# A change to a kernel

A Trainium2 kernel in raw Bass. Each change is traced through the code before it is run; then its result is given, and at the end why.

## The inputs

From the reference program:

~~~python
kernel_name = 'mk_xattn_ffn_d1_seqx_r4_38bf6c'
~~~

The reference program's inputs, by name, type and shape:

~~~text
x: float32 [4, 1024, 256]
ctx_1024: float32 [4, 154, 256]
L0_xattn_Wq: float32 [256, 256]
L0_xattn_Wk: float32 [256, 256]
L0_xattn_Wv: float32 [256, 256]
L0_xattn_Wp: float32 [256, 256]
L0_xattn_bp: float32 [256]
L0_xattn_ln_g: float32 [16]
L0_xattn_ln_b: float32 [16]
L0_ffn_W_gate_router: float32 [256, 8]
L0_ffn_expert_bias: float32 [8]
L0_ffn_Wg: float32 [8, 256, 192]
L0_ffn_Wu: float32 [8, 256, 192]
L0_ffn_Wd: float32 [8, 192, 256]
L0_ffn_Wg_s: float32 [256, 192]
L0_ffn_Wu_s: float32 [256, 192]
L0_ffn_Wd_s: float32 [192, 256]
~~~

## The kernel

This version passes the check below. Parts that the changes do not touch are left out, as marked.

~~~python
from contextlib import ExitStack
import concourse.bass as bass
from concourse import mybir
from concourse.bass import ds
import numpy as np
F32 = mybir.dt.float32
F16 = mybir.dt.float16
I32 = mybir.dt.int32
ALU = mybir.AluOpType
ACT = mybir.ActivationFunctionType
AX = mybir.AxisListType.X
P = 128
B, N, D = 4, 1024, 256
M, H, HD = 154, 16, 16
KC = D // P
GH = 4
G = H // GH
GW = GH * HD
KT = B + 1
R_ = M - P
CH = GH + 1
TT = 2
QH = 512
NB = B * N // QH
UNITS = NB * G
PIECES = B * N // (TT * P)
EARLY = 3
LATE = PIECES - 2
TILES = B * N // P
E, F = 8, 192
FC = 2
FP = F // FC
SLOTS = 2 * TILES + E
ROW = D + 2
# ... lines 35 to 44 stand in the diff
    body(0)
    with eng.Fori(1, tiles // 4 - 1) as a:
        body(a)
# ... lines 48 to 54 stand in the diff
        def sb(name, shape, dt=F32):
            return ctx.enter_context(nc.sbuf_tensor(name, shape, dt))
        def ps(name, shape, dt=F32):
            return ctx.enter_context(nc.psum_tensor(name, shape, dt))
        def sem(name):
            return ctx.enter_context(nc.semaphore(name))
        def views(memory, *shapes):
            at, out_ = 0, []
            for shape in shapes:
                n_ = int(np.prod(shape))
                v_ = memory[:, at:at + n_]
                if len(shape) == 2:
                    v_ = v_.rearrange("p (a b) -> p a b", a=shape[0])
                if len(shape) == 3:
                    v_ = v_.rearrange("p (a b c) -> p a b c", a=shape[0], b=shape[1])
                out_.append(v_)
                at += n_
            return out_
# ... lines 73 to 84 left out
        XR = sb("XR", [P, TILES, ROW])
        LG = sb("LG", [P, TILES, E])
        X2T = sb("X2T", [P, 2, TT * D])
        experts = sb("experts", [P, KC * E * 2 * F + FC * E * D])
        attn = sb("attn", [P, 2 * CH * QH + 3 * G * QH // 2])
        scores_in = sb("scores_in", [P, 2 * G * KT * P // 2 + 2 * B * G * P // 2])
        VS = sb("VS", [P, B, H, 2 * HD])
# ... lines 92 to 98 left out
        OTT = sb("OTT", [P, 2, KC, QH])
        rec = sb("rec", [P, QH])
# ... lines 101 to 107 stand in the diff
        nq = sb("nq", [P, TT, G, GH, HD])
        qs = sb("qs", [P, TT, G, GH, 2, HD], F16)
# ... lines 110 to 122 left out
        khat_f, ktmp_f, kbias_f, khl_f, cen, wq_raw, wkv_sb, kss, kln, kr, gco = views(
            scr, (KT * D,), (KT * D,), (KT * D,), (2 * KT * D,), (KC, D), (KC, D), (KC, 2 * D), (KT * H,), (KT * H,), (KT * H,), (4, HD))
        khat, ktmp, kbias = (a.rearrange("p (r d) -> p r d", d=HD) for a in (khat_f, ktmp_f, kbias_f))
# ... lines 126 to 140 stand in the diff
                "p (k q) d -> p k (q d)", k=4))
        bankS = ps("bankS", [P, GH, 512])
        bankV = ps("bankV", [P, 512])
        bankD = ps("bankD", [P, 512])
        bankQ = ps("bankQ", [P, 512])
        bankR = ps("bankR", [P, 512])
# ... lines 147 to 185 left out
        sq_ready = sem("sq_ready")
        qv_ready = sem("qv_ready")
        qr_ready = sem("qr_ready")
        qs_ready = sem("qs_ready")
# ... lines 190 to 194 left out
        s_ready = sem("s_ready")
        exp_done = sem("exp_done")
        pv_ready = sem("pv_ready")
# ... lines 198 to 202 left out
        o_done = sem("o_done")
        x2_ready = sem("x2_ready")
        x2t_ready = sem("x2t_ready")
        x2t_sb = sem("x2t_sb")
# ... lines 207 to 214 stand in the diff
        w_in = sem("w_in")
        lx_st = sem("lx_st")
        r_exp = sem("r_exp")
        r_tot = sem("r_tot")
        r_sum = sem("r_sum")
        routed = sem("routed")
        scat = [sem(f"scat{i}") for i in range(4)]
        kinds_ = ("s", "e")
        l_y, l_ov, l_ln, l_or, l_x2, l_xt, l_xs, l_lg, l_done = (
            sem("l_" + n_) for n_ in ("y", "ov", "ln", "or", "x2", "xt", "xs", "lg", "done"))
        f_ld = {k: [sem(f"{k}_ld{i}") for i in range(2)] for k in kinds_}
        f_xt, f_xc, f_gu, f_si, f_h, f_ht, f_hc, f_y, f_yd = (
# ... lines 227 to 233 left out
        def gate_bank(k):
            return bankS[:, k % 2, :]
        def down_bank(k):
            return bankS[:, 2 + k % 2, 0:D]
# ... lines 238 to 247 stand in the diff
        key_bank = bankS[:, 0:3, :].rearrange("p b n -> p (b n)")[:, 0:KT * D]
        value_bank = [bankS[:, 3, :], bankV[:, :], bankD[:, :]]
# ... lines 250 to 252 left out
        def _(sp):
            for k in range(KC):
                sp.dma_start(wkv_sb[:, k], wkv[k * P:(k + 1) * P]).then_inc(kv_in, 16)
            for dst, src in ((cen, centre), (wq_raw, wq)):
                sp.dma_start(dst, src.rearrange("(k p) n -> p k n", p=P)).then_inc(wq_in, 16)
            for k in range(KC):
                sp.dma_start(c_x[:, k, 0:KT * P], ctxT[k * P:(k + 1) * P, 0:KT * P]).then_inc(kx_in, 16)
            for dst, src in ((gb[:, 0, :], ln_g.partition_broadcast(P)), (gb[:, 1, :], ln_b.partition_broadcast(P)),
                             (own_sb[:], own), (id16[:], ident16)):
                sp.dma_start(dst, src).then_inc(g_in, 16)
            sp.dma_start(X1[:, 0:EARLY * TT, :], x_t[:, 0:EARLY * TT]).then_inc(x_rows[0], 16)
            for k in range(KC):
                sp.dma_start(c_x[:, k, KT * P:], ctxT[k * P:(k + 1) * P, KT * P:]).then_inc(v_in, 16)
            for dst, src in ((bp_sb[:], bp.partition_broadcast(P)), (id32[:], ident), (wp_sb[:], wp.rearrange("(k p) n -> p k n", p=P)),
                             (wr_sb[:], wr.rearrange("(k p) n -> p k n", p=P))):
# ... lines 268 to 274 stand in the diff
                sp.wait_ge(x2t_sb, m + 1)
                sp.dma_start(x2_cols[m], X2T[:, m % 2, :]).then_inc(x2t_st[m % 2], 16)
# ... lines 277 to 280 left out
            sp.wait_ge(kt_rd, len(halves))
            for k in range(KC):
# ... lines 283 to 323 stand in the diff
            y_t = y_rows.rearrange("(k t p) d -> p k t d", k=2, p=P)
            for c in range(TILES // CT):
# ... lines 326 to 329 left out
            sp.wait_ge(s_out, 16 * (TILES // CT))
        @block.gpsimd
        def _(pool):
# ... lines 333 to 367 left out
            for j in range(GH):
                rows = slice(32 * j, 32 * j + 32)
                if j >= 1:
                    pool.wait_ge(kr_set, j)
                pool.tensor_copy(KR[rows, :, :, :, 32 * j:32 * j + 32].rearrange("p l g b r -> p (l g) b r"),
                                 KT_[rows, :, :, B * P:].rearrange("p l g (b r) -> p (l g) b r", b=B)).then_inc(kr_set, 1)
            def biased(m):
                pool.wait_ge(qv_ready, m + 1)
                pool.tensor_tensor(X1[:, TT * m:TT * m + TT], X1[:, TT * m:TT * m + TT],
                                   bp_sb[:, :].unsqueeze(1).to_broadcast([P, TT, D]), ALU.add).then_inc(bias_done, 1)
            pool.wait_ge(kr_set, GH)
# ... lines 379 to 397 stand in the diff
                                        y_out[:, i % 4], None, bounds_check=2 * B * N - 1, oob_is_err=False).then_inc(y_st[i % 4], 16)
        @block.scalar
        def _(act):
            act.preload_act_table_set("natural_log_exp_and_others")
# ... lines 402 to 409 stand in the diff
                    act.wait_ge(qs_ready, n - 1)
                act.activation(qln[:, n % 2], qss[:, n % 2], ACT.Ln).then_inc(act_q, 1)
                act.wait_ge(act_q, n + 1)
                act.activation(qr[:, n % 2], qln[:, n % 2], ACT.Exp, scale=-0.5).then_inc(qr_ready, 1)
            def columns_out(n):
                act.wait_ge(qt_ready, n + 1)
                act.activation(qT[:, (n // 2) % 3, :, 256 * (n % 2):256 * (n % 2) + 256],
                               q_bank(n).bitcast(F16).rearrange("p (g t) -> p g t", g=G), ACT.Copy).then_inc(q_done, 1)
# ... lines 418 to 421 left out
            def value_rows(b2):
                act.wait_ge(v_rd, b2 + 1)
                act.wait_ge(v_zero, 1)
                src = value_bank[b2 % 3].rearrange("p (b h a d) -> p b h a d", b=2, a=2, d=HD)
                dst = VS[:, 2 * b2:2 * b2 + 2].rearrange("p b (h a) d -> p b h a d", a=2)
# ... lines 427 to 459 left out
            def exps(u, chunks):
# ... lines 461 to 466 left out
                for c in chunks:
                    act.wait_ge(s_ready, 2 * u + (1 if c < GH else 2))
                    act.activation(Pb[:, u % 2, c, :], bankS[:, c % GH, :], ACT.Exp,
                                   bias=bias[:, b, GH * g + c:GH * g + c + 1] if c < GH else biasR[:, b, g:g + 1]).then_inc(exp_done, 1)
            def out_root(m):
# ... lines 472 to 474 left out
                act.activation(orr[:, :], oln[:, :], ACT.Exp, scale=-0.5).then_inc(or_ready, 1)
            def out_columns(m):
                act.wait_ge(x2t_ready, m + 1)
# ... lines 478 to 483 stand in the diff
                    if g % 2 == 0:
                        m = 2 * n - 3 + g // 2
# ... lines 486 to 491 left out
                        if pc < PIECES:
                            square(pc)
                    else:
# ... lines 495 to 500 stand in the diff
            out_root(LATE - 1)
            out_columns(LATE - 1)
            for k, m in enumerate(late):
                act.wait_ge(l_ov, k + 1)
# ... lines 505 to 518 stand in the diff
                    act.activation(x_col[:, 2 * h:2 * h + 2], row_bank(h).rearrange("p (t c) -> p t c", t=2), ACT.Copy) \
                        .then_inc(f_xc["e"], 1)
            def ffn(kind, tiles):
                def gates(a):
                    for k in range(4):
                        act.wait_ge(f_gu[kind], 4 * a + (k + 1))
                        if not isinstance(a, int) or a >= 1:
                            act.wait_ge(f_h[kind], 4 * a + (k - 3))
# ... lines 527 to 537 stand in the diff
        @block.tensor
        def _(pe):
# ... lines 540 to 544 left out
            def turn_two(bank, rows):
                for t in range(TT):
                    for k in range(KC):
                        last = pe.transpose(bank[:, (t * KC + k) * P:(t * KC + k + 1) * P], rows[:, t, k * P:(k + 1) * P], id32[:, :])
                return last
            def values(b2):
                if b2 >= 3:
                    pe.wait_ge(v_rows, 2)
                for b in range(2):
                    for k in range(KC):
                        at = (2 * b2 + b + (1 if b2 >= 2 else 0)) * P
# ... lines 556 to 617 left out
            def scores(u):
# ... lines 619 to 629 left out
                for hl in range(2):
                    for j in range(GH):
                        rows = slice(32 * j, 32 * j + 32)
# ... lines 633 to 644 left out
            def weighted(u):
# ... lines 646 to 650 left out
                at = [(GW * (u % 2) + 32 * c, GW * (1 - u % 2) + 32 * c) for c in range(2)]
# ... lines 652 to 661 left out
                last.then_inc(pv_ready, 1)
# ... lines 663 to 666 left out
            def logits(bank, columns):
                return times_two(bank, E, lambda t, k: columns[:, (t * KC + k) * P:(t * KC + k + 1) * P], wr_sb)
            def turned_out(m):
                pe.wait_ge(x2_ready, m + 1)
                turn_two(bankR, XR[:, TT * m:TT * m + TT]).then_inc(x2t_ready, 1)
# ... lines 672 to 677 stand in the diff
                    scores(u)
# ... lines 679 to 681 left out
                    if g % 2 == 0:
# ... lines 683 to 685 left out
                        if pc < PIECES:
# ... lines 687 to 720 stand in the diff
                last.then_inc(f_xt["e"], 1)
            def ffn(kind, tiles):
                def four(a):
                    def up(k, e_):
                        if k % 2 == 0:
                            if kind == "e":
                                pe.wait_ge(f_xc["e"], 2 * a + (k // 2 + 1))
                            else:
                                pe.wait_ge(f_ld["s"][k // 2], 16 * a + 16)
# ... lines 730 to 761 left out
                    down(2, e_[2])
# ... lines 763 to 777 stand in the diff
            def link(ins):
                link_n[0] += 1
                ins.then_inc(pre, 1)
                dve.wait_ge(pre, link_n[0])
# ... lines 782 to 805 left out
            def stats(t0, tiles):
# ... lines 807 to 812 left out
                link(dve.tensor_scalar(qeps[:, 0:tiles], xmv[:, 0:tiles, 1], EPS, EPS, ALU.add, ALU.mult))
            def spreads(n, at):
# ... lines 815 to 821 stand in the diff
                last.then_inc(qv_ready, 1)
            def queries(n):
                dve.wait_ge(qr_ready, n + 1)
                if n >= 1:
                    dve.wait_ge(qs_ready, n)
# ... lines 827 to 897 left out
            def added(m):
# ... lines 899 to 908 left out
                dve.tensor_scalar(omv[:, :, 1], omv[:, :, 1], EPS, None, ALU.add).then_inc(ov_ready, 1)
            def out_rows(m):
# ... lines 911 to 924 stand in the diff
                    if g % 2 == 0:
# ... lines 926 to 932 left out
                        if pc < PIECES:
# ... lines 934 to 948 stand in the diff
                xr = X1[:, TT * m:TT * m + TT]
                link(dve.tensor_tensor(xr, xr, late_bank[k].rearrange("p (t d) -> p t d", t=TT), ALU.add))
# ... lines 951 to 955 left out
                link(last)
# ... lines 957 to 964 stand in the diff
                last.then_inc(l_x2, 1)
            for k, m in enumerate(late):
# ... lines 967 to 1036 stand in the diff
                    aside(dve)
                    dve.scalar_tensor_tensor(out=dest[:, ds(4 * a + 2 * h, 2)], in0=dest_f[:, h], scalar=float(B * N),
                                             in1=x_row[:, 2 * h:2 * h + 2, D], op0=ALU.mult, op1=ALU.add).then_inc(e_dst, 1)
            def ffn(kind, tiles):
                def four(a):
                    def inner(k):
                        dve.wait_ge(f_si[kind], 4 * a + (k + 1))
                        if k >= 2 or not isinstance(a, int) or a >= 1:
                            dve.wait_ge(f_ht[kind], 4 * a + (k - 1))
                        dve.tensor_tensor(h_in[:, k % 2], act_g[:, k], gate_bank(k)[:, F:2 * F], ALU.mult).then_inc(f_h[kind], 1)
                    def columns(k):
                        dve.wait_ge(f_ht[kind], 4 * a + (k + 1))
                        aside(dve)
                        dve.tensor_copy(h_col[0:FP, k], (bankQ, bankR)[k % 2][0:FP, 0:D]).then_inc(f_hc[kind], 1)
                    def result(k):
                        dve.wait_ge(f_y[kind], 4 * a + (k + 1))
                        if kind == "s":
                            aside(dve)
                            xt = X1[:, ds(4 * a + k, 1), :].rearrange("p o d -> p (o d)")
                            dve.tensor_tensor(xt, xt, down_bank(k), ALU.add).then_inc(f_yd["s"], 1)
                        else:
                            if not isinstance(a, int) or a >= 1:
                                dve.wait_ge(y_st[k], 16 * a)
                            aside(dve)
                            dve.tensor_copy(y_out[:, k], down_bank(k)).then_inc(f_yd["e"], 1)
                    inner(0)
                    inner(1)
                    columns(0)
                    inner(2)
                    columns(1)
                    result(0)
                    inner(3)
                    columns(2)
                    result(1)
                    columns(3)
                    result(2)
# ... lines 1073 to 1083 stand in the diff
                    for t in range(CT):
                        tile = c * CT + t
# ... lines 1086 to 1092 left out
def kernel(**inputs):
# ... lines 1094 to 1102 left out
    a["ctxT"] = np.ascontiguousarray(np.concatenate([c[:, :, :P].reshape(D, B * P), rest.reshape(D, P), np.tile(rest, (1, 1, GH)).reshape(D, B * P)], axis=1))
# ... lines 1104 to 1119 left out
    a["wd_s"] = g["L0_ffn_Wd_s"]
    a["e_bias"] = g["L0_ffn_expert_bias"]
# ... lines 1122 to 1127 stand in the diff
    a["fill_c"][:, D] = NOWHERE
    nc = _bacc.Bacc("TRN2", target_bir_lowering=False, num_devices=1)
# ... lines 1130 to 1136 stand in the diff
~~~

## The check

Each version is built for the chip and then run in the instruction-level simulator with its race detector on. The run must end, and the outputs must be finite and agree with the reference within bounds. A version can fail by a data race, a semaphore race, a deadlock, NaN or inf, wrong values, a read of memory that it has not written, or a refusal by the build. The simulator fills memory that was never written with NaN and refuses most reads of bytes that still belong to an earlier tile.

## Change 1, to the kernel above

~~~diff
--- before.py
+++ after.py
@@ -35,10 +35,15 @@
 SCALE = 8.0 / HD
 EPS = 1e-5
 GUARD = 64.0
-SORTED = SLOTS * P
 NOWHERE = 1 << 15
+QUADS = TILES // 4
+PARTS = 4
+PT = TILES // PARTS
+PP = PIECES // PARTS
+REGION = B * N
+NOROW = E * REGION
+ROWS = NOROW + P
 BIG = 1e30
-FILLS = 12
 CT = 4
 CS = 4
 def quads(eng, tiles, body):
@@ -48,7 +53,7 @@
     body(tiles // 4 - 1)
 def more(a, tiles):
     return not (isinstance(a, int) and a == tiles // 4 - 1)
-def build(nc, x, xT, ctxT, wq, wkv, wp, bp, ln_g, ln_b, centre, ident, ident16, own, wr, wgu, wd, wgu_s, wd_s, e_bias, tri_c, rev_c, tok_c, tst_c, fill_c,
+def build(nc, x, xT, ctxT, wq, wkv, wp, bp, ln_g, ln_b, centre, ident, ident16, own, wr, wgu, wd, wgu_s, wd_s, e_bias, tri_c, rev_c, reg_c, tok_c, tst_c, fill_c,
           x2_cols, sorted_rows, y_rows, out):
     ctx = ExitStack()
     with ctx:
@@ -101,7 +106,7 @@
         xstat = sb("xstat", [P, EARLY * TT, 6])
         xmv = sb("xmv", [P, EARLY * TT, 2])
         qeps = sb("qeps", [P, EARLY * TT])
-        sq = sb("sq", [P, 2, TT * D])
+        route = sb("route", [P, 2 * P + 3 * E + TILES + 9 * PT * E + 8 * PT + 3 * E + 2 * PT + 4 * TILES])
         qss = sb("qss", [P, 2, TT * H])
         qln = sb("qln", [P, 2, TT * H])
         qr = sb("qr", [P, 2, TT * H])
@@ -126,15 +131,17 @@
         khl = khl_f.bitcast(F16).rearrange("p (l t h a d) -> p l t h a d", l=2, t=KT, h=H, a=2)
         c_x, = views(XR[:, :, :].rearrange("p t r -> p (t r)"), (KC, (KT + B) * P))
         early_x = [x_in[:, 0], x_in[:, 1], OTT[:, 0].rearrange("p k t -> p (k t)")[:, 0:KC * TT * P].rearrange("p (k t) -> p k t", k=KC)]
-        empty = XR[:, TILES - 1, :]
         wgu_sb, wd_sb = views(experts[:, :], (KC, E, 2 * F), (FC, E, D))
         ya, = views(experts[:, :], (CS, 2 * CT, D))
-        (tri, ones, ebias, rev, tokens, tstart, ex, sc, sbias, cand, oh1, oh2, cum_a, cum_b, slot, small, etf, wts, pos_f, etile, pos,
-         wide, dest_f, dest) = views(attn[:, :], (P,), (P,), (E,), (E,), (TILES,), (SLOTS,), *[(TILES, E)] * 9, (16, TILES), (SLOTS,), (2, TILES),
-                                     (2, TILES), (SLOTS,), (2, TILES), (SLOTS, E), (2, 2), (SLOTS,))
+        (tri, ones, ebias, rev, region, tokens, ex, sc, sbias, cand, oh1, oh2, cum_a, cum_b, slot, small, carry, total, base, pos_f, pos, wts) = views(
+            route[:, :], (P,), (P,), (E,), (E,), (E,), (TILES,), *[(PT, E)] * 9, (8, PT), (E,), (E,), (E,), (2, PT), (2, TILES), (2, TILES))
+        pos = pos.bitcast(I32)
+        (tstart, wide, etf, etile, behind, rowt, dest_f, dest, zero, count, padded, sums, spare, spare_at) = views(
+            attn[:, :], (SLOTS,), (SLOTS, E), (SLOTS,), (SLOTS,), (SLOTS,), (SLOTS,), (2, 2), (SLOTS,), (ROW,), (2, E), (E,), (2, E), (2, E), (E,))
         etile = etile.bitcast(I32)
-        pos = pos.bitcast(I32)
+        rowt = rowt.bitcast(I32)
         dest = dest.bitcast(I32)
+        spare_at = spare_at.bitcast(I32)
         x_col, act_g, h_in, h_col = views(scores_in[:, :], (4, D), (4, F), (2, F), (4, D))
         x_row, y_out = views(VS[:, :, :, :].rearrange("p b h d -> p (b h d)"), (4, ROW), (4, D)) if False else (
             views(VS[:, :, :, :].rearrange("p b h d -> p (b h d)"), (4, ROW))[0], VR[:, :, :, :].rearrange("p b g d -> p (b g) d").rearrange(
@@ -207,8 +214,10 @@
         lg_ready = sem("lg_ready")
         x2t_st = [sem("x2t_st0"), sem("x2t_st1")]
         s_out = sem("s_out")
-        filled = sem("filled")
-        fill_in = sem("fill_in")
+        nowhere_set = sem("nowhere_set")
+        t_in = sem("t_in")
+        placed = sem("placed")
+        spares = sem("spares")
         aside_n = {e_.engine: sem(f"aside{n_}") for n_, e_ in enumerate((nc.sync, nc.scalar, nc.vector))}
         r_in = sem("r_in")
         ws_in = sem("ws_in")
@@ -238,10 +247,11 @@
         def row_bank(h):
             return (bankV[:, :], bankD[:, :])[h]
         late = range(LATE, PIECES)
-        late_bank = [bankS[:, 0, :], bankS[:, 1, :]]
+        late_bank = [bankV[:, :], bankD[:, :]]
         block = ctx.enter_context(nc.Block())
         def aside(eng):
             eng.sem_inc(aside_n[eng.engine], 1)
+        squares = lambda n: X2T[:, n, :] if n < 2 else nq[:, :, :, :, :].rearrange("p t g j d -> p (t g j d)")
         q_bank = lambda n: bankR[:, :] if n == 1 else bankQ[:, :]
         halves = [(hl, g) for hl in range(2) for g in range(G)]
         turn_bank = [bankS[:, 3, :], bankV[:, :], bankD[:, :]]
@@ -268,7 +278,10 @@
                 sp.dma_start(dst, src).then_inc(c_in, 16)
             for b, (t0, t1) in enumerate(((EARLY * TT, 16), (16, TILES))):
                 sp.dma_start(X1[:, t0:t1, :], x_t[:, t0:t1]).then_inc(x_rows[b + 1], 16)
-            sp.dma_start(empty, fill_c).then_inc(fill_in, 16)
+            for dst, src in ((tri, tri_c[0]), (ones, tri_c[1]), (ebias, e_bias.partition_broadcast(P)), (rev, rev_c), (region, reg_c), (carry, reg_c),
+                             (tokens, tok_c)):
+                sp.dma_start(dst, src).then_inc(r_in, 16)
+            sp.dma_start(sorted_rows[E * REGION // P], fill_c).then_inc(nowhere_set, 16)
             for dst, src in ((wgus_sb[:], wgu_s.rearrange("(k p) f -> p k f", p=P)), (wds_sb[0:FP], wd_s.rearrange("(k p) d -> p k d", p=FP))):
                 sp.dma_start(dst, src).then_inc(ws_in, 16)
             def store(m):
@@ -283,41 +296,41 @@
                 sp.dma_start(wgu_sb[:, k], wgu[k * P:(k + 1) * P]).then_inc(w_in, 16)
             for k in range(FC):
                 sp.dma_start(wd_sb[0:FP, k], wd[k * FP:(k + 1) * FP]).then_inc(w_in, 16)
-            sp.wait_ge(fill_in, 16)
             for m in range(LATE):
                 store(m)
-                if m < FILLS:
-                    few = SLOTS // FILLS
-                    sp.dma_start(sorted_rows[few * m:few * (m + 1)].rearrange("s p r -> p s r"),
-                                 empty.unsqueeze(1).to_broadcast([P, few, ROW])).then_inc(filled, 16)
+            def load_shared(a):
+                for h in range(2):
+                    if a >= 1:
+                        sp.wait_ge(f_gu["s"], 4 * a + (2 * h - 2))
+                    if a < QUADS - 1:
+                        sp.wait_ge(x2t_st[h], 16 * (a + 1))
+                    sp.dma_start(x_col[:, 2 * h:2 * h + 2], x2_cols[2 * a + h].rearrange("p (t c) -> p t c", t=2)).then_inc(f_ld["s"][h], 16)
+            sp.wait_ge(s_ready, 2 * UNITS)
+            load_shared(0)
             sp.wait_ge(pv_ready, UNITS)
-            for dst, src in ((tri, tri_c[0]), (ones, tri_c[1]), (ebias, e_bias.partition_broadcast(P)), (rev, rev_c), (tokens, tok_c),
-                             (tstart, tst_c)):
-                sp.dma_start(dst, src).then_inc(r_in, 16)
+            for dst, src in ((tstart, tst_c), (zero, fill_c)):
+                sp.dma_start(dst, src).then_inc(t_in, 16)
+            load_shared(1)
             for k, m in enumerate(late):
                 sp.wait_ge(l_xs, k + 1)
                 sp.dma_start(x2_cols[m], X2T[:, k, :]).then_inc(lx_st, 16)
-            for p in range(2):
-                sp.wait_ge(x2t_st[p], 16 * (LATE // 2))
+            for a in range(2, QUADS - 1):
+                load_shared(a)
             sp.wait_ge(lx_st, 16 * len(late))
-            def load_shared(a):
-                for h in range(2):
-                    if not isinstance(a, int) or a >= 1:
-                        sp.wait_ge(f_gu["s"], 4 * a + (2 * h - 2))
-                    aside(sp)
-                    sp.dma_start(x_col[:, 2 * h:2 * h + 2], x2_cols[ds(2 * a + h, 1), :, :].rearrange("o p (t c) -> p (o t) c", t=2)) \
-                        .then_inc(f_ld["s"][h], 16)
-            quads(sp, TILES, load_shared)
+            load_shared(QUADS - 1)
             for i in range(4):
-                sp.wait_ge(scat[i], 16 * (2 * TILES // 4))
+                sp.wait_ge(scat[i], 16 * ((2 * TILES + E) // 4))
+            sp.wait_ge(routed, 1)
+            sp.wait_ge(nowhere_set, 16)
             def load_rows(a):
                 for h in range(2):
                     if not isinstance(a, int) or a >= 1:
                         sp.wait_ge(f_xt["e"], 2 * a + (h - 1))
                         sp.wait_ge(e_dst, 2 * a + (h - 1))
                     aside(sp)
-                    sp.dma_start(x_row[:, 2 * h:2 * h + 2], sorted_rows[ds(4 * a + 2 * h, 2), :, :].rearrange("t p r -> p t r")) \
-                        .then_inc(f_ld["e"][h], 16)
+                    for k in (2 * h, 2 * h + 1):
+                        at = sp.value_load(rowt[0:1, ds(4 * a + k, 1)], min_val=0, max_val=ROWS // P - 1)
+                        sp.dma_start(x_row[:, k], sorted_rows[ds(at, 1), :, :].rearrange("o p r -> p (o r)")).then_inc(f_ld["e"][h], 16)
             quads(sp, SLOTS, load_rows)
             for i in range(4):
                 sp.wait_ge(y_st[i], 4 * SLOTS)
@@ -379,19 +392,43 @@
             for b in range(3):
                 pool.wait_ge(x_rows[b], 16)
             pool.wait_ge(c_in, 16 * 4)
+            n_scat = [0]
+            def scatter(rows, index):
+                pool.indirect_dma_start(sorted_rows.rearrange("s p r -> (s p) r"), bass.IndirectOffsetOnAxis(ap=index, axis=0), rows, None,
+                                        bounds_check=ROWS - 1, oob_is_err=False).then_inc(scat[n_scat[0] % 4], 16)
+                n_scat[0] += 1
+            def scattered(c, j):
+                t, k = PT * c + j // 2, j % 2
+                scatter(XR[:, t, :], pos[:, k, t:t + 1])
             for m in range(PIECES):
                 biased(m)
                 n = m + EARLY + 1
                 if m >= 1 and n < PIECES:
                     load(n)
+                if m >= PIECES - 5 and m < PIECES - 1:
+                    pool.wait_ge(placed, 1)
+                    pool.wait_ge(x2_ready, PP)
+                    for j in range(4 * (m - PIECES + 5), 4 * (m - PIECES + 6)):
+                        scattered(0, j)
+            pool.wait_ge(placed, 2)
+            pool.wait_ge(x2_ready, 2 * PP)
+            for j in range(2 * PT):
+                pool.wait_ge(pv_ready, UNITS - 8 + j // 2)
+                scattered(1, j)
+            pool.wait_ge(placed, 3)
+            pool.wait_ge(x2_ready, 3 * PP)
+            for j in range(2 * PT):
+                scattered(2, j)
+            pool.wait_ge(placed, 4)
+            pool.wait_ge(x2_ready, LATE)
             pool.wait_ge(l_x2, len(late))
-            pool.wait_ge(x2_ready, LATE)
-            pool.wait_ge(filled, 16 * FILLS)
-            pool.wait_ge(routed, 1)
-            for n in range(2 * TILES):
-                t, k = divmod(n, 2)
-                pool.indirect_dma_start(sorted_rows.rearrange("s p r -> (s p) r"), bass.IndirectOffsetOnAxis(ap=pos[:, k, t:t + 1], axis=0),
-                                        XR[:, t, :], None, bounds_check=SORTED - 1, oob_is_err=False).then_inc(scat[n % 4], 16)
+            for j in range(2 * PT):
+                pool.wait_ge(f_gu["s"], min(TILES, 12 + j))
+                scattered(3, j)
+            pool.wait_ge(spares, 1)
+            pool.wait_ge(t_in, 16 * 2)
+            for e in range(E):
+                scatter(zero, spare_at[:, e:e + 1])
             for i in range(SLOTS):
                 pool.wait_ge(f_yd["e"], i + 1)
                 pool.indirect_dma_start(y_rows, bass.IndirectOffsetOnAxis(ap=dest[:, i:i + 1], axis=0),
@@ -402,8 +439,8 @@
             def square(n):
                 act.wait_ge(u_ready, n + 1)
                 if n >= 2:
-                    act.wait_ge(qv_ready, n - 1)
-                act.activation(sq[:, n % 2], q_bank(n), ACT.Square).then_inc(sq_ready, 1)
+                    act.wait_ge(qs_ready, n)
+                act.activation(squares(n), q_bank(n), ACT.Square).then_inc(sq_ready, 1)
             def root(n):
                 act.wait_ge(qv_ready, n + 1)
                 if n >= 2:
@@ -478,6 +515,10 @@
                 if m >= 2:
                     act.wait_ge(x2t_st[m % 2], 16 * (m // 2))
                 act.activation(X2T[:, m % 2, :], bankR[:, :], ACT.Copy).then_inc(x2t_sb, 1)
+            def logit_exps(c):
+                if c >= 1:
+                    act.wait_ge(r_tot, c)
+                act.activation(ex, LG[:, PT * c:PT * c + PT, :], ACT.Exp, scale=-1.0).then_inc(r_exp, 1)
             for n in range(NB):
                 for g in range(G):
                     u, pc = G * n + g, q_piece(n, g)
@@ -495,6 +536,10 @@
                         exps(u, (0,))
                         if pc < PIECES:
                             root(pc)
+                        c, step = divmod(u // 2 - 6, PP)
+                        if c >= 0 and step == 0:
+                            act.wait_ge(o_done, PP * c + PP)
+                            logit_exps(c)
                         exps(u, (1, 2, 3, 4))
                         if pc < PIECES:
                             columns_out(pc)
@@ -505,14 +550,6 @@
                 act.activation(late_r[:, k], late_mv[:, k, :, 1], ACT.Ln).then_inc(l_ln, 1)
                 act.wait_ge(l_ln, k + 1)
                 act.activation(late_r[:, k], late_r[:, k], ACT.Exp, scale=-0.5).then_inc(l_or, 1)
-            for k, m in enumerate(late):
-                act.wait_ge(l_xt, k + 1)
-                act.wait_ge(x2t_st[k], 16 * (LATE // 2))
-                act.activation(X2T[:, k, :], late_bank[k], ACT.Copy).then_inc(l_xs, 1)
-            act.wait_ge(o_done, LATE)
-            act.wait_ge(l_done, len(late))
-            act.wait_ge(r_in, 16 * 6)
-            act.activation(ex[:], LG[:], ACT.Exp, scale=-1.0).then_inc(r_exp, 1)
             def columns(a):
                 for h in range(2):
                     act.wait_ge(f_xt["e"], 2 * a + (h + 1))
@@ -527,11 +564,20 @@
                         act.activation(act_g[:, k], gate_bank(k)[:, 0:F], ACT.Silu).then_inc(f_si[kind], 1)
                     if kind == "e" and more(a, tiles):
                         columns(a + 1)
-                if kind == "e":
-                    columns(0)
-                quads(act, tiles, gates)
-            ffn("s", TILES)
-            ffn("e", SLOTS)
+                return gates
+            shared = ffn("s", TILES)
+            shared(0)
+            for k, m in enumerate(late):
+                act.wait_ge(l_xt, k + 1)
+                act.wait_ge(x2t_st[k], 16 * (LATE // 2))
+                act.activation(X2T[:, k, :], late_bank[k], ACT.Copy).then_inc(l_xs, 1)
+            act.wait_ge(o_done, LATE)
+            act.wait_ge(l_done, len(late))
+            logit_exps(PARTS - 1)
+            for a in range(1, QUADS):
+                shared(a)
+            columns(0)
+            quads(act, SLOTS, ffn("e", SLOTS))
             for c in range(TILES // CT):
                 act.wait_ge(c_sum, c + 1)
                 act.dma_start(out.rearrange("(t p) d -> p t d", p=P)[:, c * CT:(c + 1) * CT], X1[:, c * CT:(c + 1) * CT]).then_inc(s_out, 16)
@@ -672,6 +718,12 @@
             def routed_out(m):
                 pe.wait_ge(x2t_sb, m + 1)
                 logits(bankR, X2T[:, m % 2]).then_inc(lg_ready, 1)
+            def counts(c, bank):
+                if c == 0:
+                    pe.wait_ge(r_in, 16 * 7)
+                pe.wait_ge(r_tot, c + 1)
+                pe.matmul(bank[:, TT * E:TT * E + E], tri, total, start=True, stop=True)
+                pe.matmul(bank[:, TT * E + E:TT * E + 2 * E], ones, total, start=True, stop=True).then_inc(r_sum, 1)
             for n in range(NB):
                 for g in range(G):
                     u, pc = G * n + g, q_piece(n, g)
@@ -687,34 +739,30 @@
                             project(pc)
                         if m >= 0:
                             routed_out(m)
+                        c, step = divmod(u // 2 - 8, PP)
+                        if c >= 0 and step == 0:
+                            counts(c, bankR)
                     else:
                         m = 2 * n - 2 + g // 2
                         if m >= 0:
                             if m >= 1:
                                 pe.wait_ge(o_done, m)
+                            c, step = divmod(u // 2 - 8, PP)
+                            if c >= 0 and step == 0:
+                                pe.wait_ge(placed, c + 1)
                             out_project(m, bankR).then_inc(y_ready, 1)
                         if pc < PIECES:
                             turned_queries(pc)
             weighted(UNITS - 1)
             turned_out(LATE - 1)
             routed_out(LATE - 1)
-            pe.wait_ge(exp_done, CH * UNITS)
+            counts(2, bankR)
             for k, m in enumerate(late):
                 out_project(m, late_bank[k]).then_inc(l_y, 1)
-            for k, m in enumerate(late):
-                pe.wait_ge(l_x2, k + 1)
-                turn_two(late_bank[k], XR[:, TT * m:TT * m + TT]).then_inc(l_xt, 1)
-            for k, m in enumerate(late):
-                pe.wait_ge(l_xs, k + 1)
-                logits(late_bank[k], X2T[:, k]).then_inc(l_lg, 1)
-            pe.wait_ge(r_in, 16 * 6)
-            pe.wait_ge(r_tot, 1)
-            pe.matmul(bankQ[:, 0:E], tri, small[:, 0, 0:E], start=True, stop=True)
-            pe.matmul(bankQ[:, E:2 * E], ones, small[:, 0, 0:E], start=True, stop=True).then_inc(r_sum, 1)
             def expert(tile):
                 return pe.value_load(etile[0:1, ds(tile, 1)], min_val=0, max_val=E - 1)
             def transposes(a, h):
-                pe.wait_ge(f_ld["e"][h], 16 * a + 16)
+                pe.wait_ge(f_ld["e"][h], 32 * a + 32)
                 for t in range(2):
                     for k in range(KC):
                         last = pe.transpose(row_bank(h)[:, (t * KC + k) * P:(t * KC + k + 1) * P], x_row[:, 2 * h + t, k * P:(k + 1) * P], id32[:, :])
@@ -763,15 +811,28 @@
                     if kind == "e" and more(a, tiles):
                         transposes(a + 1, 1)
                     down(3, e_[3])
-                if kind == "e":
-                    transposes(0, 0)
-                    transposes(0, 1)
-                quads(pe, tiles, four)
+                return four
             pe.wait_ge(ws_in, 16 * 2)
-            ffn("s", TILES)
+            pe.wait_ge(placed, 3)
+            shared = ffn("s", TILES)
+            shared(0)
+            for k, m in enumerate(late):
+                pe.wait_ge(l_x2, k + 1)
+                turn_two(late_bank[k], XR[:, TT * m:TT * m + TT]).then_inc(l_xt, 1)
+            for k, m in enumerate(late):
+                pe.wait_ge(l_xs, k + 1)
+                logits(late_bank[k], X2T[:, k]).then_inc(l_lg, 1)
+            shared(1)
+            shared(2)
+            pe.wait_ge(l_done, len(late))
+            counts(3, late_bank[0])
+            for a in range(3, QUADS):
+                shared(a)
             pe.wait_ge(w_in, 16 * (KC + FC))
             pe.wait_ge(routed, 1)
-            ffn("e", SLOTS)
+            transposes(0, 0)
+            transposes(0, 1)
+            quads(pe, SLOTS, ffn("e", SLOTS))
         @block.vector
         def _(dve):
             link_n = [0]
@@ -815,7 +876,7 @@
                 dve.wait_ge(sq_ready, n + 1)
                 if n >= 2:
                     dve.wait_ge(qr_ready, n - 1)
-                link(dve.tensor_reduce(qss[:, n % 2], sq[:, n % 2].rearrange("p (h d) -> p h d", d=HD), AX, ALU.add))
+                link(dve.tensor_reduce(qss[:, n % 2], squares(n).rearrange("p (h d) -> p h d", d=HD), AX, ALU.add))
                 for t in range(TT):
                     last = dve.tensor_scalar(qss[:, n % 2, t * H:(t + 1) * H], qss[:, n % 2, t * H:(t + 1) * H], 1.0 / HD,
                                              qeps[:, at + t:at + t + 1], ALU.mult, ALU.add)
@@ -911,14 +972,59 @@
                 dve.wait_ge(or_ready, m + 1)
                 if m == 0:
                     dve.wait_ge(v_rows, 4)
-                if m == PIECES - 1:
-                    dve.wait_ge(filled, 16 * FILLS)
                 for t in range(TT):
                     last = dve.tensor_scalar(XR[:, TT * m + t, 0:D], X1[:, TT * m + t], omv[:, t, 0:1], orr[:, t:t + 1], ALU.subtract, ALU.mult)
                 last.then_inc(x2_ready, 1)
             def out_logits(m):
                 dve.wait_ge(lg_ready, m + 1)
                 dve.tensor_copy(LG[:, TT * m:TT * m + TT, :], bankR[:, 0:TT * E].rearrange("p (t e) -> p t e", e=E)).then_inc(o_done, 1)
+            tile_of = lambda a: a.unsqueeze(2).to_broadcast([P, PT, E])
+            of_e = lambda a: a.unsqueeze(1).to_broadcast([P, PT, E])
+            def scored(c):
+                if c == 0:
+                    dve.wait_ge(r_in, 16 * 7)
+                dve.wait_ge(r_exp, c + 1)
+                link(dve.tensor_scalar(ex, ex, 1.0, None, ALU.add))
+                link(dve.reciprocal(sc, ex))
+                link(dve.tensor_tensor(sbias, sc, of_e(ebias), ALU.add))
+            def chosen(k):
+                oh = (oh1, oh2)[k]
+                link(dve.tensor_reduce(small[:, 1], sbias, AX, ALU.max))
+                link(dve.tensor_tensor(cand, sbias, tile_of(small[:, 1]), ALU.is_equal))
+                link(dve.tensor_tensor(cand, cand, of_e(rev), ALU.mult))
+                link(dve.tensor_reduce(small[:, 2 + k], cand, AX, ALU.max))
+                link(dve.tensor_tensor(oh, cand, tile_of(small[:, 2 + k]), ALU.is_equal))
+                link(dve.tensor_tensor(cand, oh, sc, ALU.mult))
+                link(dve.tensor_reduce(small[:, 4 + k], cand, AX, ALU.add))
+                if k == 0:
+                    link(dve.scalar_tensor_tensor(out=sbias, in0=oh, scalar=-BIG, in1=sbias, op0=ALU.mult, op1=ALU.add))
+            def counted(c):
+                link(dve.tensor_tensor(cum_a, oh1, oh2, ALU.add))
+                a_, b_ = cum_a, cum_b
+                for step_ in (1, 2, 4):
+                    dve.tensor_copy(b_[:, 0:step_], a_[:, 0:step_])
+                    link(dve.tensor_tensor(b_[:, step_:], a_[:, step_:], a_[:, 0:PT - step_], ALU.add))
+                    a_, b_ = b_, a_
+                if c >= 1:
+                    dve.wait_ge(r_sum, c)
+                dve.tensor_copy(total, a_[:, PT - 1, :]).then_inc(r_tot, 1)
+                link(dve.tensor_tensor(slot, a_, oh1, ALU.subtract))
+                link(dve.tensor_tensor(slot, slot, oh2, ALU.subtract))
+                link(dve.tensor_tensor(small[:, 6], small[:, 4], small[:, 5], ALU.add))
+                link(dve.tensor_scalar(small[:, 6], small[:, 6], 1e-20, None, ALU.add))
+                link(dve.reciprocal(small[:, 7], small[:, 6]))
+                link(dve.tensor_tensor(wts[:, :, PT * c:PT * c + PT], small[:, 4:6], small[:, 7].unsqueeze(1).to_broadcast([P, 2, PT]), ALU.mult))
+            def places_of(c, bank):
+                dve.wait_ge(r_sum, c + 1)
+                link(dve.tensor_tensor(base, carry, bank[:, TT * E:TT * E + E], ALU.add))
+                link(dve.tensor_tensor(carry, carry, bank[:, TT * E + E:TT * E + 2 * E], ALU.add))
+                link(dve.tensor_tensor(slot, slot, of_e(base), ALU.add))
+                for k, oh in enumerate((oh1, oh2)):
+                    link(dve.tensor_tensor(cand, slot, oh, ALU.mult))
+                    link(dve.tensor_reduce(pos_f[:, k], cand, AX, ALU.add))
+                link(dve.tensor_copy(pos[:, :, PT * c:PT * c + PT], pos_f))
+                link(dve.tensor_copy(XR[:, PT * c:PT * c + PT, D], tokens[:, PT * c:PT * c + PT]))
+                dve.tensor_scalar(XR[:, PT * c:PT * c + PT, D + 1], small[:, 2], -1.0, float(E), ALU.mult, ALU.add).then_inc(placed, 1)
             for n in range(NB):
                 for g in range(G):
                     u, pc = G * n + g, q_piece(n, g)
@@ -934,15 +1040,27 @@
                             spreads(pc, 0)
                         if m >= 0:
                             out_logits(m)
+                        c, step = divmod(u // 2 - 7, PP)
+                        if c >= 0 and step == 0:
+                            chosen(1)
+                        if c >= 0 and step == 1:
+                            places_of(c, bankR)
                     else:
                         m = 2 * n - 2 + g // 2
                         if pc < PIECES:
                             queries(pc)
                         if m >= 0:
                             added(m)
+                        c, step = divmod(u // 2 - 6, PP)
+                        if c >= 0 and step == 0:
+                            scored(c)
+                            chosen(0)
+                        if c >= 0 and step == 1:
+                            counted(c)
             norm(UNITS - 2)
             out_rows(LATE - 1)
             out_logits(LATE - 1)
+            places_of(2, bankR)
             def moments(k, m):
                 dve.wait_ge(l_y, k + 1)
                 dve.wait_ge(bias_done, m + 1)
@@ -957,8 +1075,6 @@
                 dve.tensor_scalar(late_mv[:, k, :, 1], late_mv[:, k, :, 1], EPS, None, ALU.add).then_inc(l_ov, 1)
             def rows_of(k, m):
                 dve.wait_ge(l_or, k + 1)
-                if m == PIECES - 1:
-                    dve.wait_ge(filled, 16 * FILLS)
                 for t in range(TT):
                     last = dve.tensor_scalar(XR[:, TT * m + t, 0:D], X1[:, TT * m + t], late_mv[:, k, t, 0:1], late_r[:, k, t:t + 1],
                                              ALU.subtract, ALU.mult)
@@ -967,70 +1083,38 @@
                 moments(k, m)
             for k, m in enumerate(late):
                 rows_of(k, m)
-            for k, m in enumerate(late):
-                dve.wait_ge(l_lg, k + 1)
-                dve.tensor_copy(LG[:, TT * m:TT * m + TT, :], late_bank[k][:, 0:TT * E].rearrange("p (t e) -> p t e", e=E)).then_inc(l_done, 1)
-            dve.wait_ge(r_exp, 1)
-            tile_of = lambda a: a.unsqueeze(2).to_broadcast([P, TILES, E])
-            of_e = lambda a: a.unsqueeze(1).to_broadcast([P, TILES, E])
-            link(dve.tensor_scalar(ex, ex, 1.0, None, ALU.add))
-            link(dve.reciprocal(sc, ex))
-            link(dve.tensor_tensor(sbias, sc, of_e(ebias), ALU.add))
-            for k, oh in enumerate((oh1, oh2)):
-                link(dve.tensor_reduce(small[:, 1], sbias, AX, ALU.max))
-                link(dve.tensor_tensor(cand, sbias, tile_of(small[:, 1]), ALU.is_equal))
-                link(dve.tensor_tensor(cand, cand, of_e(rev), ALU.mult))
-                link(dve.tensor_reduce(small[:, 2 + k], cand, AX, ALU.max))
-                link(dve.tensor_tensor(oh, cand, tile_of(small[:, 2 + k]), ALU.is_equal))
-                link(dve.tensor_tensor(cand, oh, sc, ALU.mult))
-                link(dve.tensor_reduce(small[:, 4 + k], cand, AX, ALU.add))
-                if k == 0:
-                    link(dve.scalar_tensor_tensor(out=sbias, in0=oh, scalar=-BIG, in1=sbias, op0=ALU.mult, op1=ALU.add))
-            link(dve.tensor_tensor(cum_a, oh1, oh2, ALU.add))
-            a_, b_ = cum_a, cum_b
-            step_ = 1
-            while step_ < TILES:
-                dve.tensor_copy(b_[:, 0:step_], a_[:, 0:step_])
-                link(dve.tensor_tensor(b_[:, step_:], a_[:, step_:], a_[:, 0:TILES - step_], ALU.add))
-                a_, b_ = b_, a_
-                step_ *= 2
-            dve.tensor_copy(small[:, 0, 0:E], a_[:, TILES - 1, :]).then_inc(r_tot, 1)
-            link(dve.tensor_tensor(slot, a_, oh1, ALU.subtract))
-            link(dve.tensor_tensor(slot, slot, oh2, ALU.subtract))
-            link(dve.tensor_tensor(small[:, 6], small[:, 4], small[:, 5], ALU.add))
-            link(dve.tensor_scalar(small[:, 6], small[:, 6], 1e-20, None, ALU.add))
-            link(dve.reciprocal(small[:, 7], small[:, 6]))
-            for k in range(2):
-                last = dve.tensor_tensor(wts[:, k], small[:, 4 + k], small[:, 7], ALU.mult)
-            link(last)
-            dve.wait_ge(r_sum, 1)
-            n_i = small[:, 9, 0:E].bitcast(I32)
-            link(dve.tensor_scalar(n_i, bankQ[:, E:2 * E], float(P - 1), None, ALU.add))
-            link(dve.tensor_scalar(n_i, n_i, 7, 7, ALU.arith_shift_right, ALU.logical_shift_left))
-            link(dve.tensor_copy(small[:, 10, 0:E], n_i))
-            a_, b_ = small[:, 10, 0:E], small[:, 11, 0:E]
-            link(dve.tensor_copy(small[:, 12, 0:E], a_))
-            for step_ in (1, 2, 4):
-                dve.tensor_copy(b_[:, 0:step_], a_[:, 0:step_])
-                link(dve.tensor_tensor(b_[:, step_:], a_[:, step_:], a_[:, 0:E - step_], ALU.add))
-                a_, b_ = b_, a_
-            ends = a_
-            link(dve.tensor_tensor(small[:, 12, 0:E], ends, small[:, 12, 0:E], ALU.subtract))
-            link(dve.tensor_tensor(small[:, 12, 0:E], small[:, 12, 0:E], bankQ[:, 0:E], ALU.add))
-            link(dve.tensor_tensor(slot, slot, of_e(small[:, 12, 0:E]), ALU.add))
-            for k, oh in enumerate((oh1, oh2)):
-                link(dve.tensor_tensor(cand, slot, oh, ALU.mult))
-                link(dve.tensor_reduce(pos_f[:, k], cand, AX, ALU.add))
-            link(dve.tensor_copy(pos, pos_f))
-            link(dve.tensor_tensor(wide, tstart.unsqueeze(2).to_broadcast([P, SLOTS, E]), ends.unsqueeze(1).to_broadcast([P, SLOTS, E]), ALU.is_ge))
-            link(dve.tensor_reduce(etf, wide, AX, ALU.add))
-            link(dve.tensor_scalar(etf, etf, float(E - 1), None, ALU.min))
-            link(dve.tensor_copy(etile, etf))
-            link(dve.tensor_copy(XR[:, :, D], tokens))
-            dve.tensor_scalar(XR[:, :, D + 1], small[:, 2], -1.0, float(E), ALU.mult, ALU.add).then_inc(routed, 1)
+            def spare_rows():
+                dve.wait_ge(t_in, 16 * 2)
+                link(dve.tensor_tensor(count[:, 0], carry, region, ALU.subtract))
+                n_i = count[:, 1].bitcast(I32)
+                link(dve.tensor_scalar(n_i, count[:, 0], float(P - 1), None, ALU.add))
+                link(dve.tensor_scalar(n_i, n_i, 7, 7, ALU.arith_shift_right, ALU.logical_shift_left))
+                link(dve.tensor_copy(padded, n_i))
+                link(dve.tensor_tensor(spare[:, 0], carry, tokens[:, 0:1].to_broadcast([P, E]), ALU.add))
+                link(dve.tensor_tensor(spare[:, 1], region, padded, ALU.add))
+                link(dve.tensor_tensor(spare[:, 1], spare[:, 0], spare[:, 1], ALU.is_ge))
+                link(dve.scalar_tensor_tensor(out=spare[:, 0], in0=spare[:, 1], scalar=float(2 * NOROW), in1=spare[:, 0], op0=ALU.mult, op1=ALU.add))
+                dve.tensor_copy(spare_at, spare[:, 0]).then_inc(spares, 1)
+            def tile_tables():
+                a_, b_ = padded, sums[:, 0]
+                for n_, step_ in enumerate((1, 2, 4)):
+                    dve.tensor_copy(b_[:, 0:step_], a_[:, 0:step_])
+                    link(dve.tensor_tensor(b_[:, step_:], a_[:, step_:], a_[:, 0:E - step_], ALU.add))
+                    a_, b_ = b_, sums[:, 1 - n_ % 2]
+                ends = a_
+                link(dve.tensor_tensor(wide, tstart.unsqueeze(2).to_broadcast([P, SLOTS, E]), ends.unsqueeze(1).to_broadcast([P, SLOTS, E]), ALU.is_ge))
+                link(dve.tensor_reduce(etf, wide, AX, ALU.add))
+                link(dve.tensor_tensor(wide, wide, padded.unsqueeze(1).to_broadcast([P, SLOTS, E]), ALU.mult))
+                link(dve.tensor_reduce(behind, wide, AX, ALU.add))
+                link(dve.tensor_tensor(behind, tstart, behind, ALU.subtract))
+                link(dve.scalar_tensor_tensor(out=behind, in0=etf, scalar=float(REGION), in1=behind, op0=ALU.mult, op1=ALU.add))
+                link(dve.tensor_scalar(behind, behind, float(NOROW), 1.0 / P, ALU.min, ALU.mult))
+                link(dve.tensor_copy(rowt, behind))
+                link(dve.tensor_scalar(etf, etf, float(E - 1), None, ALU.min))
+                dve.tensor_copy(etile, etf).then_inc(routed, 1)
             def places(a):
                 for h in range(2):
-                    dve.wait_ge(f_ld["e"][h], 16 * a + 16)
+                    dve.wait_ge(f_ld["e"][h], 32 * a + 32)
                     aside(dve)
                     dve.tensor_tensor(dest_f[:, h], x_row[:, 2 * h:2 * h + 2, D + 1], etf[:, ds(4 * a + 2 * h, 2)], ALU.not_equal).then_inc(e_chain, 1)
                     dve.wait_ge(e_chain, 2 * a + (h + 1))
@@ -1073,11 +1157,26 @@
                     if kind == "e" and more(a, tiles):
                         places(a + 1)
                     result(3)
-                if kind == "e":
-                    places(0)
-                quads(dve, tiles, four)
-            ffn("s", TILES)
-            ffn("e", SLOTS)
+                return four
+            shared = ffn("s", TILES)
+            shared(0)
+            for k, m in enumerate(late):
+                dve.wait_ge(l_lg, k + 1)
+                dve.tensor_copy(LG[:, TT * m:TT * m + TT, :], late_bank[k][:, 0:TT * E].rearrange("p (t e) -> p t e", e=E)).then_inc(l_done, 1)
+            scored(PARTS - 1)
+            chosen(0)
+            chosen(1)
+            shared(1)
+            counted(PARTS - 1)
+            shared(2)
+            places_of(PARTS - 1, late_bank[0])
+            spare_rows()
+            shared(3)
+            tile_tables()
+            for a in range(4, QUADS):
+                shared(a)
+            places(0)
+            quads(dve, SLOTS, ffn("e", SLOTS))
             for c in range(TILES // CT):
                 dve.wait_ge(c_ld[c % CS], 32 * (c // CS + 1))
                 for k in range(2):
@@ -1122,6 +1221,7 @@
     row = np.arange(P)
     a["tri_c"] = np.stack([row[:, None] < row[None, :], np.ones((P, P), bool)]).astype(np.float32)
     a["rev_c"] = np.tile(np.arange(E, 0, -1, dtype=np.float32), (P, 1))
+    a["reg_c"] = np.tile(np.arange(E, dtype=np.float32) * REGION, (P, 1))
     a["tok_c"] = (np.arange(TILES)[None, :] * P + row[:, None]).astype(np.float32)
     a["tst_c"] = np.tile(np.arange(SLOTS, dtype=np.float32) * P, (P, 1))
     a["fill_c"] = np.zeros((P, ROW), np.float32)
@@ -1130,7 +1230,7 @@
     args = {n: nc.dram_tensor(f"in_{n}", v.shape, mybir.dt.from_np(v.dtype), kind="ExternalInput").ap() for n, v in a.items()}
     out = nc.dram_tensor("out", (B * N, D), F32, kind="ExternalOutput").ap()
     scratch = {n: nc.dram_tensor(n, shape, F32, kind="Internal").ap() for n, shape in (
-        ("x2_cols", (PIECES, P, TT * D)), ("sorted_rows", (SLOTS, P, ROW)), ("y_rows", (2 * B * N, D)))}
+        ("x2_cols", (PIECES, P, TT * D)), ("sorted_rows", (ROWS // P, P, ROW)), ("y_rows", (2 * B * N, D)))}
     build(nc, **args, **scratch, out=out)
     r = _run(nc, [{f"in_{n}": v for n, v in a.items()}], core_ids=[0])
     return r.results[0]["out"].reshape(_OUT)
~~~

### Trace

1. Hunks in order.
   - Constants: PARTS=4, PT=8, PP=4, REGION=4096, NOROW=32768, ROWS=32896.
   - `sq` gives way to `route`, and routing views move from `attn` to `route`.
   - Semaphores `nowhere_set`, `t_in`, `placed`, `spares` arrive; `filled`, `fill_in` go.
   - `late_bank` becomes bankV and bankD; `squares` uses X2T and `nq`.
   - SP: early `r_in`, one sentinel tile, interleaved `load_shared`, `rowt`-indexed `load_rows`.
   - Pool: scatters in four parts, then spare rows.
   - Scalar: `logit_exps(c)`, and late work after `shared(0)`.
   - Tensor: `counts(c, bank)` in bankR or bankV, and late work between shared quads.
   - Vector: `scored`, `chosen`, `counted`, `places_of`, `spare_rows`, `tile_tables`.
   - Host: `reg_c` and a larger `sorted_rows`.

2. Do the views fit? `route` needs 256+24+32+576+64+24+16+128 = 1120 floats, which equals its declaration. The `attn` tables end near 1,350 of 8192 floats. `route` replaces 1024 floats, so growth is 384 bytes.

3. Is `tstart` or `zero` loaded over live attention data? `sp.wait_ge(pv_ready, UNITS)` stands before both loads, so the last weighted product has been made. DVE and Pool wait for `t_in` at 32, which is both DMAs.

4. Are the squares safe in `nq`? For n>=2, `act.wait_ge(qs_ready, n)` waits for n completed query rounds, the same count that `queries(n)` waits for before it rewrites `nq`. `spreads` reads `nq` with a link before `qv_ready`, and `queries` needs `root`, hence that increment. X2T halves 0 and 1 are first reused by `out_columns`, long after those reads. The inner lines of `queries` are left out.

5. Routing arithmetic. Expert e owns rows 4096e to 4096e+4095. Two choices per token are distinct, so a count never exceeds 4096. For an unused slot `etf`=8, `behind`>=32768, `min` gives 32768, and `rowt`=256, the sentinel tile, within `max_val`=256. A spare index at or past `region+padded` gains 65536 and is above ROWS-1=32895, hence dropped. `sums` alternates 0,1,0, so `padded` survives for the multiply.

6. Counts. `r_in`: seven DMAs, 112. `scat[i]`: 64+8=72 scatters, 18 each, and SP waits for 16*18. `f_ld["e"][h]`: two DMAs per trip, waits 32a+32. `x2t_st[h]`: 14 stores, 7 per half; a=6 waits for 112, and store m+2 cannot start before store m has finished, because `out_columns` waits for it. These agree.

7. Can the interleaving deadlock? SP issues `load_shared(1)` after f_gu 2 and 4, which come from `shared(0)`; PE runs `shared(0)` before late work. Late stores follow `l_xs`, which Scalar gives after its own `shared(0)`. DVE's `scored(3)` needs `r_exp` 4, from `logit_exps(3)`, which needs `l_done` from DVE just before. PE's `counts(3)` follows `shared(2)` and needs `r_tot` 4, given by DVE before its `shared(2)`. DVE's `places_of(3)` follows its `shared(2)`. Pool's part waits reach placed 4 and f_gu 27. No cycle.

8. Loop schedule, with q=u//2. Scalar runs `logit_exps` at odd q=6, 10, 14; the matching `out_logits` is m=q-3=3, 7, 11, so o_done is 4, 8, 12 as needed. DVE does `counted` at odd q=7, 11, 15 and `places_of` at even q=8, 12 and after the loop. PE does `counts` at even q=8, 12 and after the loop. `counts(0)` waits for r_tot 1, already met at q=7.

9. Who else is in bankR when `counts` writes? At even q=8, m=5, PE runs `routed_out(5)`: `logits(bankR, X2T[:, m % 2]).then_inc(lg_ready, 1)`. Directly after, `counts(0, bankR)` waits only for r_in and `pe.wait_ge(r_tot, c + 1)`, then writes `bank[:, TT * E:TT * E + E]` and the next eight columns, columns 16 to 31 of bankR on all 128 partitions.

10. DVE in that same step runs `out_logits(5)`: `dve.wait_ge(lg_ready, m + 1)`, then `tensor_copy(..., bankR[:, 0:TT * E]...)`, a read of columns 0 to 15 of bankR, then `o_done`. Does anything order that read before the count matmuls? The r_tot increment was one step earlier on DVE, so it says nothing about `out_logits(5)`. The next wait for o_done on PE is in the odd step, before `out_project`. `placed` also comes after. So the read and both matmul writes start from the same event, lg_ready, with no edge.

11. Are the bytes disjoint, and does that close it? The columns are disjoint, but the Trainium skill's PSUM page says that a TensorE write and a VectorE read in one bank and quadrant collide even at disjoint columns, that the hardware does not arbitrate, and that guarding must be by bank. The suspicion stands. It recurs at q=12 and in `counts(2, bankR)` right behind `routed_out(LATE - 1)`, where DVE reads logits of piece 13. For `counts(3)` the code has `pe.wait_ge(l_done, len(late))`, so that one is ordered.

12. Remaining banks. `late_bank` in bankV and bankD is not used by `shared`, which has bankS, bankQ and bankR; `pe.wait_ge(placed, 3)` frees bankR before `shared(0)`. Expert transposes into bankV wait for `routed`, which follows `places_of(3)`. Dropping the exp_done wait costs nothing in bankS if `weighted(31)` waits for the exponentials it consumes; those lines are left out.

13. Scatter against the sentinel DMA: scatters go to rows below 32768 (real and spare), the sentinel is tile 256, and SP waits for `nowhere_set` before reading. Rows are disjoint.

14. Weighing. Values, counts and progress come out right. The one open place is the unordered pair in bankR: `out_logits` reading while `counts` writes, at three sites, the first at q=8. Bytes do not overlap, so the forecast of failure rests on conflicts being judged per bank. The expected first failure is a PSUM bank conflict there.

Verdict before the run: it fails with a data race (chance of passing: 42 in 100).

### Result

The version failed with a data race.

~~~text
PsumBankConflict: PSUM bank conflict (core 0): DVE READ(bankR) and the earlier PE WRITE(bankR) both use PSUM bank 7, partitions 0-31, and nothing orders them: the earlier instruction is PE instruction #642 and engine DVE is only synchronized with PE instructions through #640.
Prior Instruction I-2744 :  PE Matmult out=[dt.float32@bankR_set+24:[[512, 128], [1, 8]]] in=[dt.float32@route_set+960:[[1120, 128], [1, 8]], dt.float32@route_set+128:[[1120, 128], [1, 128]]] start_tensor_calc=True stop_tensor_calc=True tile_size=(128, 128) tile_position=(0, 0)  update:S[r_sum]++1
Current Instruction I-4835 : DVE TensorCopy wait:S[lg_ready]>=6 out=[dt.float32@LG_set+80:[[256, 128], [1, 16]]] in=[dt.float32@bankR_set:[[512, 128], [1, 16]]]  update:S[o_done]++1
~~~

## Trying a fix

Steps 9 to 11 found it: PE #642 is the `tri` matmul of `counts(0, bankR)` at columns 24 to 31's neighbour half, starting at column 24 as printed, and the DVE copy with `lg_ready` at 6 is `out_logits(5)`. PE needs `o_done` before each bankR count, including `counts(2, bankR)`.

~~~diff
--- before.py
+++ after.py
@@ -742,4 +742,5 @@
                         c, step = divmod(u // 2 - 8, PP)
                         if c >= 0 and step == 0:
+                            pe.wait_ge(o_done, m + 1)
                             counts(c, bankR)
                     else:
@@ -757,4 +758,5 @@
             turned_out(LATE - 1)
             routed_out(LATE - 1)
+            pe.wait_ge(o_done, LATE)
             counts(2, bankR)
             for k, m in enumerate(late):
~~~

The waits ask for `o_done` 6, 10 and 14, each given by the `out_logits` copy that DVE issues before `places_of`, so no cycle arises. `counts(3)` keeps its `l_done` wait. The remaining risk is a later fault that the first one hid, such as scatters against the sentinel DMA or the late banks after the dropped `exp_done` wait; left-out lines leave part of that unproved. Passing is more likely than not. Chance of passing: 72 in 100.

The patched version passed the check.

The run confirms that the `o_done` waits end the conflict; the patched version was not run on a chip. They cure the fault and keep the change whole. Given up is the overlap of the count matmuls with DVE's logits copy. The wait could also stand inside `counts` for c below 3. The wait before `counts(2, bankR)` was not tested alone. The `m` in the first wait is set on left-out lines of PE; that it is q-3 is taken from Scalar's printed `m = 2 * n - 3 + g // 2`, and the message's `lg_ready` at 6 agrees with it. The try's "PE #642 is the `tri` matmul" is false: `bankR_set+24` and `route_set+128` mark `ones`.

## Why change 1 failed

The rule comes from the Trainium skill's page on PSUM: a TensorE write and a VectorE read of one bank and quadrant at the same time collide even at disjoint columns, so the two must be ordered whenever they share a bank and quadrant.

Before the change the counts went to `bankQ`, once, behind `pe.wait_ge(r_tot, 1)`. DVE raised that `r_tot` only after it had copied all the logits, the late ones included.

A chip would be harmed if the two overlapped: the page reports `PSUM_COLLISION` and wrong read data (not run).

The trace in hindsight. The forecast of failure was right. Steps 9 to 11 decided it: they name the reader, the writer and the bank.

Two phrases are false. Step 10 says the read and the writes "start from the same event, lg_ready". Only DVE's copy waits on `lg_ready`; `counts` waits on `r_in` and `r_tot` and merely follows the logits in PE's queue. The missing edge stands regardless. Step 7 says that PE runs `shared(0)` "before late work", but the two late `out_project` calls stand before it; only the late transposes and logits follow.

The recounted sums hold: 1120 floats, 18 scatters per semaphore, f_gu up to 27. Step 12 rests on left-out lines of `weighted`, and step 4 partly on those of `queries`. The patched version passed with these parts unchanged, which settles both for the simulator only.

To carry over. When new matmuls are placed behind others in a PSUM bank that another engine is about to read, look for a wait that orders them after that read, directly or through a later semaphore; disjoint columns do not help within one bank and quadrant. A semaphore that the reader raised before that read does not stand in for it.
